# A change to a kernel

A Trainium2 kernel in raw Bass. Each change is traced through the code before it is run; then its result is given, and at the end why.

## The inputs

From the reference program:

~~~python
kernel_name = 'mk_conv_preact_d4_conv_nchw16_r4_77368a'
~~~

The reference program's inputs, by name, type and shape:

~~~text
x: float32 [8, 16, 128, 128]
L0_conv_w_experts: float32 [3, 16, 16, 3, 3]
L0_conv_bias: float32 [16]
L0_conv_fc_w: float32 [3, 16]
L0_conv_fc_b: float32 [3]
L1_conv_weight: float32 [16, 1, 3, 3]
L3_conv_w1: float32 [64, 128]
L3_conv_w2: float32 [64, 64]
L3_conv_w3: float32 [64, 64]
L3_conv_w4: float32 [64, 64]
L3_conv_w5: float32 [64, 64]
~~~

## The kernel

This version passes the check below. Parts that the changes do not touch are left out, as marked.

~~~python
from contextlib import ExitStack
import numpy as np
import concourse.bass as bass
from concourse import mybir
F32 = mybir.dt.float32
F32R = mybir.dt.float32r
ALU = mybir.AluOpType
ACT = mybir.ActivationFunctionType
AX = mybir.AxisListType
B, C, H, W = 8, 16, 128, 128
R = 8
K = H // R
P = R * C
N = K * W
Q = 4
KB = K // Q
CH = KB * W
EXPERTS = 3
HID = 64
M = P // 32
BOX = 17
RAD = BOX // 2
PITCH = W + BOX
EPS = 1e-5
WIN = 2 * R * C // 4
ORDER = (0, 2, 1, 3)
LAYERS = 4
CONSTS = {}
def _constants():
    r, c = np.divmod(np.arange(P), C)
    dr = r[None, :] - r[:, None]
    same = c[None, :] == c[:, None]
    row = np.arange(P) // C % 4
    o, oc = np.divmod(np.arange(2 * C), C)
    early = [("group", (c[None, :] // 2 == c[:, None] // 2) / (2 * R)),
             ("chan", same / R),
             ("neg_half", np.full((P, 1), -0.5)),
             ("tap_mask", np.stack([np.arange(2)[None, :] == row[:, None] - kh for kh in range(3)], 1)),
             ("ones", np.ones((P, P)))]
    channel = [("spread", np.arange(C)[:, None] == c[None, :])]
    late = [("ident", np.eye(P))]
    for kh in range(3):
        late.append((f"tap{kh}", (c[:, None] == oc[None, :]) & (row[:, None] == o[None, :] + kh)))
    late += [("box_above", same & (dr <= 0)), ("box_own", same), ("box_below", same & (dr >= 0))]
    f = np.arange(P) % HID
    late.append(("fold", (f // 32 * 8 + f % 8)[:, None] == np.arange(C)[None, :]))
    tables = []
    for n, parts in enumerate((early, channel, late)):
        at, cols = 0, []
# ... lines 50 to 57 left out
def build(nc, x, w_experts, conv_bias, fc_w, fc_b, w_depth, w1, w2, w3, w4, w5, con_early, con_channel, con_late, out):
    with ExitStack() as ctx:
        def sb(name, shape, dtype=F32):
            return ctx.enter_context(nc.sbuf_tensor(name, shape, dtype))
        def pb(name, shape):
            return ctx.enter_context(nc.psum_tensor(name, shape, F32))
        def sem(name):
            return ctx.enter_context(nc.semaphore(name))
        def const(name, rows=None):
            table, at, n = CONSTS[name]
            return tables[table][0:rows or tables[table].shape[0], at:at + n]
        xs = sb("xs", [P, B * N])
        y0 = sb("y0", [P, K, W + 2])
# ... lines 71 to 74 left out
        box_sum = sb("box_sum", [P, K + 2, PITCH])
        y3 = box_sum[:, 1:K + 1, 0:W + 2]
        near_sum = sb("near_sum", [P, K, W])
        stack = [sb(f"stack{m}", [P, K, W]) for m in range(M)]
        box_mat = sb("box_mat", [P, 3, P])
        u = sb("u", [P, M, CH])
        g = sb("g", [P, M, CH])
        g_last = sb("g_last", [P, M, CH])
        u_flat = u[:, :, :].rearrange("p m n -> p (m n)")
        g_flat = g[:, :, :].rearrange("p m n -> p (m n)")
        con0 = sb("con0", list(con_early.shape))
        NAT = 4 * P
        CHANNEL = con_channel.shape[1]
        LATE = con_late.shape[1]
        wc_in = u_flat[0:C, NAT + CHANNEL:NAT + CHANNEL + EXPERTS * C * 9].rearrange("c (n t) -> c n t", t=9)
        w1raw = g_flat[:, LATE:LATE + P]
        w5raw = g_flat[0:HID, LATE + P:LATE + 2 * P].rearrange("p (a b) -> p a b", b=HID)
        w1eff = g_flat[:, LATE + 2 * P:LATE + 2 * P + C]
        small = g_flat[:, LATE + 2 * P + C:]
        wd_in, bias_in, fcb_in = small[0:C, 0:9], small[0:C, 9:10], small[0:1, 10:10 + EXPERTS]
        tables = [con0[:, :], u_flat[0:C, NAT:NAT + CHANNEL], g_flat[:, 0:LATE]]
        wnat = u_flat[:, 0:NAT].rearrange("p (m n) -> p m n", n=P)
        wc = sb("wc", [P, EXPERTS, C, 9])
        wmix = sb("wmix", [P, 2, C * 9])
        t0 = sb("t0", [P, 3, 2 * C])
        tpart = sb("tpart", [P, 2, 3, 2 * C])
        wd = sb("wd", [P, 9])
        t1 = sb("t1", [P, 3, 2 * C])
        bias0 = sb("bias0", [P, 1])
        fcT = sb("fcT", [C, EXPERTS])
        fcb = sb("fcb", [P, EXPERTS])
        wT = sb("wT", [P, 4, P])
        w5T = sb("w5T", [P, 2, 32])
        bn = [sb(f"bn{k}", [P, Q, 6]) for k in range(4)]
        stat = sb("stat", [P, 4, 9])
        ms = [stat[:, k, 0:2] for k in range(4)]
        gs = [stat[:, k, 2:5] for k in range(4)]
        nv = [stat[:, k, 5:7] for k in range(4)]
        st = [stat[:, k, 7:9] for k in range(4)]
        pooled = sb("pooled", [C, 1])
        fcp = sb("fcp", [C, EXPERTS])
        logit = sb("logit", [P, EXPERTS])
        nmax = sb("nmax", [P, 1])
        ex = sb("ex", [P, EXPERTS + 1])
        route = sb("route", [P, EXPERTS])
        pz = pb("pz", [P, M, CH])
        pc = pb("pc", [P, 2, CH])
        po = pb("po", [P, CH])
        psm = pb("psm", [P, 512])
        s_early = sem("s_early")
        s_channel = sem("s_channel")
        s_late = sem("s_late")
        s_weights = sem("s_weights")
        x_loaded = sem("x_loaded")
        zeroed = sem("zeroed")
        setup_dve = sem("setup_dve")
        setup_pe = sem("setup_pe")
        setup_pool = sem("setup_pool")
# ... lines 133 to 147 left out
        win1_in = sem("win1_in")
        stack_in = [sem(f"stack_in{h}") for h in range(2)]
        conv_mm = [sem(f"conv_mm{k}") for k in range(3)]
        conv_evac = [sem(f"conv_evac{k}") for k in range(3)]
# ... lines 152 to 156 left out
        folded = sem("folded")
        z_mm = sem("z_mm")
        relu_done = sem("relu_done")
        clip_done = sem("clip_done")
        exp_done = sem("exp_done")
        g_written = sem("g_written")
        out_mm = sem("out_mm")
        out_evac = sem("out_evac")
        out_stored = sem("out_stored")
        xv = x.rearrange("b c (k r) w -> b r c k w", r=R)
        ov = out.rearrange("b c (k r) w -> b r c k w", r=R)
        def sample(i, j=None):
            if j is None:
                return xs[:, bass.ds(i * N, N)]
            return xs[:, bass.ds(i * N + j * CH, CH)]
        def blocks(t, j):
            return t[:, j * KB:(j + 1) * KB, :]
        def rows2(c):
            return y2[:, BOX:BOX + K * PITCH].rearrange("p (k w) -> p k w", w=PITCH)[:, c * KB:(c + 1) * KB, 0:W]
        def own_rows(t, c):
            return t[:, 1 + c * KB:1 + (c + 1) * KB, :]
        STAT = Q + 5
        NORM = 2
        ROUTE = 6
        MIX = 5
        SPREAD = 5
        WIN0 = 14 * 16
        WIN1 = 12 * 16
        LOAD = 16
        STACK = 10 * 16
        Y0 = 8
        def zn(j, q, l, m):
            return j * (Q * LAYERS * M) + (q * LAYERS + l) * M + m + 1
        def clips(j, q):
            return (1, 3) if isinstance(j, int) and (j == B - 1 or j == B - 2 and q == 0) else ()
        def carried(j, q):
            return isinstance(j, int) and j == B - 1 and q < Q - 1
        def steps(j, q, l, m, counted):
            n = sum(LAYERS * len(counted(i, p)) for i in range(j + 1) for p in range(Q) if (i, p) < (j, q))
            c = counted(j, q)
            return n + l * len(c) + c.index(m) + 1
        def clip_n(j, q, l, m):
            return steps(j, q, l, m, clips)
        def relu_n(j, q, l, m):
            if not isinstance(j, int):
                return zn(j, q, l, m)
            return steps(j, q, l, m, lambda i, p: [a for a in range(M) if a not in clips(i, p)])
        def elus(l):
            return g_last if l == LAYERS - 1 else g
        def pair_banks(i, k, n):
            return pz[:, 2:4, :] if isinstance(i, int) and (i, k, n) in ((0, 0, 1), (0, 1, 1), (1, 0, 1)) else pc
        def chunk_bank(i, c):
            if isinstance(i, int) and i == 0:
                return pz[:, c, :] if c < 2 else pc[:, c - 2, :]
            return pc[:, c % 2, :]
        def loaded(i):
            return LOAD if isinstance(i, int) and i == 0 else LOAD * (i + 2)
        def has(i):
            return not isinstance(i, int) or 0 <= i < B
        def part_before(t, p):
            if p:
                return t - 1, p - 1
            return None if isinstance(t, int) and t == 1 else (t - 2, Q - 1)
        def rounds(eng, one):
            one(1)
            with eng.Fori(2, B - 3) as t:
                one(t)
            for t in range(B - 3, B + 1):
                one(t)
        def spread(eng, i):
            eng.wait_ge(mix_step, i * MIX + MIX)
            if not (isinstance(i, int) and i == 0):
                eng.wait_ge(conv_mm[0], 2 * i)
            mixed = wmix[:, 0, :].rearrange("p (o a b) -> p a b o", a=3, b=3)
            mask = const("tap_mask").rearrange("p (a r) -> p a r", a=3)
            for kh in range(3):
                part = tpart[:, kh - 1, :, :] if kh else t0[:, :, :]
                eng.tensor_tensor(
                    part.rearrange("p b (r o) -> p b r o", o=C),
                    mixed[:, kh, :, :].unsqueeze(2).to_broadcast([P, 3, 2, C]),
                    mask[:, kh, :].unsqueeze(1).unsqueeze(3).to_broadcast([P, 3, 2, C]), ALU.mult).then_inc(spread_step, 1)
            eng.wait_ge(spread_step, i * SPREAD + 2)
            eng.tensor_tensor(t0[:, :, :], t0[:, :, :], tpart[:, 0, :, :], ALU.add).then_inc(spread_step, 1)
            eng.wait_ge(spread_step, i * SPREAD + 4)
            eng.tensor_tensor(t0[:, :, :], t0[:, :, :], tpart[:, 1, :, :], ALU.add).then_inc(spread_step, 1)
        def around(y, win, h, last):
            a, b = h * WIN, WIN - h * WIN
            lo, hi = h * K // 2, (h + 1) * K // 2
            first, end = max(lo, 1), min(hi, K - 1)
            if last:
                return [(win[1][b + 3 * C:b + 4 * C, lo:end], y[0:C, lo + 1:end + 1])]
            return [(win[0][b:b + WIN, lo:hi], y[C:5 * C, lo:hi]),
                    (win[1][a:a + WIN, lo:hi], y[3 * C:7 * C, lo:hi]),
                    (win[0][a + C:a + WIN, lo:hi], y[0:3 * C, lo:hi]),
                    (win[0][a:a + C, first:hi], y[7 * C:P, first - 1:hi - 1]),
                    (win[1][b:b + 3 * C, lo:hi], y[5 * C:P, lo:hi])]
        def windows0(eng, i, halves, last):
            for h in halves:
                eng.wait_ge(y0_written, Y0 * i + Y0 // 2 * (h + 1))
                for dst, rows in around(y0, win0, h, False):
                    eng.dma_start(dst, rows).then_inc(win0_in, 16)
                dst, rows = ((win0[1][3 * C:4 * C, K - 1:K], y0[6 * C:7 * C, K - 1:K]) if h else
                             (win0[0][0:C, 0:1], y0[C:2 * C, 0:1]))
                eng.dma_start(dst, rows).then_inc(win0_in, 16)
            if last:
                eng.wait_ge(y0_written, Y0 * i + Y0)
                for h in range(2):
                    for dst, rows in around(y0, win0, h, True):
                        eng.dma_start(dst, rows).then_inc(win0_in, 16)
        def windows1(eng, i, halves, last):
            for h in halves:
                eng.wait_ge(y1_written, 2 * i + h + 1)
                for dst, rows in around(y1, win1, h, False):
                    eng.dma_start(dst, rows).then_inc(win1_in, 16)
            if last:
                eng.wait_ge(y1_written, 2 * i + 2)
                for h in range(2):
                    for dst, rows in around(y1, win1, h, True):
                        eng.dma_start(dst, rows).then_inc(win1_in, 16)
        def stacks(eng, i, h):
            eng.wait_ge(near_rows, Q * i + 2 * h + 2)
            if not (isinstance(i, int) and i == 0):
                eng.nop(nofuse=True)
                eng.wait_ge(z_mm, zn(i - 1, 2 * h + 1, 0, M - 1))
                eng.nop(nofuse=True)
            lo, hi = h * K // 2, (h + 1) * K // 2
            up, down = max(lo, 1), max(lo - 1, 0)
            for m in range(M):
                a, b = max(2 * m - 1, 0), min(2 * m + 3, R)
                at = C * (a - 2 * m + 1)
                eng.dma_start(stack[m][at:at + C * (b - a), lo:hi], near_sum[C * a:C * b, lo:hi]).then_inc(stack_in[h], 16)
                eng.dma_start(stack[m][4 * C:6 * C, lo:hi], y3[2 * C * m:2 * C * m + 2 * C, lo:hi, 1:W + 1]).then_inc(stack_in[h], 16)
            eng.dma_start(stack[0][0:C, up:hi], near_sum[7 * C:P, up - 1:hi - 1]).then_inc(stack_in[h], 16)
            eng.dma_start(stack[3][3 * C:4 * C, down:hi - 1], near_sum[0:C, down + 1:hi]).then_inc(stack_in[h], 16)
        block = ctx.enter_context(nc.Block())
        @block.sync
        def _(sp):
            def load(i):
                sp.dma_start(xs[:, bass.ds(i * N, N)].rearrange("p (k w) -> p k w", w=W), xv[i]).then_inc(x_loaded, 16)
            def load_rows(i, first, end):
                sp.dma_start(xs[first * C:end * C, i * N:(i + 1) * N].rearrange("p (k w) -> p k w", w=W),
                             xv[i][first:end]).then_inc(x_loaded, 16)
            load(0)
            sp.dma_start(tables[0], con_early).then_inc(s_early, 16)
            def store(j):
                sp.wait_ge(out_evac, Q * j + Q)
                sp.dma_start(ov[j] if isinstance(j, int) else ov[bass.ds(j, 1)].rearrange("b r c k w -> (b r) c k w"),
                             xs[:, bass.ds(j * N, N)].rearrange("p (k w) -> p k w", w=W)).then_inc(out_stored, 16)
            def one(t):
                if has(t - 2):
                    store(t - 2)
                if has(t + 1):
                    sp.wait_ge(conv_mm[1], 2 * (t + 1))
                    sp.nop(nofuse=True)
                    windows1(sp, t + 1, range(2), True)
                first = isinstance(t, int) and t == 1
                if first:
                    sp.wait_ge(x_loaded, loaded(4))
                    load(5)
                if has(t + 2):
                    sp.wait_ge(conv_mm[0], 2 * (t + 2))
                    sp.nop(nofuse=True)
                    windows0(sp, t + 2, range(2), True)
                if has(t):
                    stacks(sp, t, 0)
                    stacks(sp, t, 1)
                if first:
                    sp.wait_ge(x_loaded, loaded(5))
                    load(6)
                    sp.wait_ge(x_loaded, loaded(6))
                    load(7)
            sp.wait_ge(x_loaded, LOAD)
            sp.dma_start(tables[2], con_late).then_inc(s_late, 16)
            load_rows(1, 0, R // 2)
            sp.wait_ge(zeroed, N_ZEROED)
            windows0(sp, 0, (0,), True)
            load_rows(1, R // 2, R)
            sp.wait_ge(x_loaded, LOAD * 3)
            load(2)
            windows1(sp, 0, (0,), True)
            sp.wait_ge(conv_mm[0], 2)
            windows0(sp, 1, (0,), True)
            sp.wait_ge(x_loaded, loaded(2))
            load(3)
            sp.wait_ge(conv_mm[0], 4)
            windows0(sp, 2, range(2), True)
            sp.wait_ge(conv_mm[1], 2)
            windows1(sp, 1, (0,), True)
            stacks(sp, 0, 0)
            sp.wait_ge(x_loaded, loaded(3))
            load(4)
            rounds(sp, one)
            store(B - 1)
            sp.wait_ge(out_stored, B * LOAD)
        @block.gpsimd
        def _(pool):
            pool.memset(wnat[:, :, :], 0.0).then_inc(zeroed, 1)
            pool.memset(w5T[:, :, :], 0.0).then_inc(zeroed, 1)
            pool.memset(win1[0][:, 0, :], 0.0).then_inc(zeroed, 1)
            pool.memset(win1[1][:, K - 1, :], 0.0).then_inc(zeroed, 1)
            for at in (0, W + 1):
                pool.memset(y1[:, :, at:at + 1], 0.0).then_inc(zeroed, 1)
            pool.memset(y2[:, :], 0.0).then_inc(zeroed, 1)
            pool.memset(box_sum[:, 0, :], 0.0).then_inc(zeroed, 1)
            pool.memset(box_sum[:, K + 1, :], 0.0).then_inc(zeroed, 1)
            pool.memset(stack[0][:, 0, :], 0.0).then_inc(zeroed, 1)
            pool.memset(stack[3][:, K - 1, :], 0.0).then_inc(zeroed, 1)
            pool.wait_ge(zeroed, N_ZEROED)
            pool.wait_ge(s_early, 16)
            def scales(i, k):
                pool.wait_ge(stat_step[k], i * STAT + STAT)
                if k < 2 and not (isinstance(i, int) and i == 0):
                    pool.wait_ge((y0_written, y1_written)[k], (Y0, 2)[k] * i)
                pool.tensor_tensor(st[k][:, 0:1], nv[k][:, 1:2], const("neg_half"), ALU.pow).then_inc(norm_step[k], 1)
                pool.wait_ge(norm_step[k], i * NORM + 1)
                pool.nop(nofuse=True)
                pool.tensor_scalar(st[k][:, 1:2], gs[k][:, 0:1], st[k][:, 0:1], -1.0, ALU.mult, ALU.mult).then_inc(norm_step[k], 1)
            def mix(i):
                n = MIX * i
                src = [wc[:, e, :, :].rearrange("p o t -> p (o t)") for e in range(EXPERTS)]
                pool.wait_ge(route_step, i * ROUTE + ROUTE)
                pool.nop(nofuse=True)
                pool.tensor_scalar(wmix[:, 0, :], src[0], route[:, 0:1], None, ALU.mult).then_inc(mix_step, 1)
                for e in range(1, EXPERTS):
                    if e > 1:
                        pool.wait_ge(mix_step, n + 2 * e - 1)
                        pool.nop(nofuse=True)
                    pool.tensor_scalar(wmix[:, 1, :], src[e], route[:, e:e + 1], None, ALU.mult).then_inc(mix_step, 1)
                    pool.wait_ge(mix_step, n + 2 * e)
                    pool.tensor_tensor(wmix[:, 0, :], wmix[:, 0, :], wmix[:, 1, :], ALU.add).then_inc(mix_step, 1)
            def normal2(i, c):
                if c == 0:
                    pool.wait_ge(norm_step[2], i * NORM + NORM)
                    pool.wait_ge(box_rows, Q * i)
                rows = rows2(c)
                one, two = (st[2][:, n:n + 1].unsqueeze(2).to_broadcast([P, KB, W]) for n in range(2))
                pool.tensor_tensor(rows, sample(i, c).rearrange("p (k w) -> p k w", w=W), one, ALU.mult).then_inc(y2_scaled, 1)
                pool.wait_ge(y2_scaled, Q * i + c + 1 - Q)
                pool.tensor_tensor(rows, rows, two, ALU.add).then_inc(y2_written, 1)
            def edges3(i):
                pool.wait_ge(conv_mm[2], Q * i + Q)
                pool.nop(nofuse=True)
                for at in (0, W + 1):
                    pool.memset(y3[:, :, at:at + 1], 0.0).then_inc(y3_edges, 1)
            def near_sums(i, c):
                if c == 0:
                    for h in range(2):
                        pool.wait_ge(stack_in[h], STACK * i)
                pool.wait_ge(y3_edges, 2 * i + 2)
                pool.wait_ge(y3_written, 2 * i + c // 2 + 1)
                y, o = blocks(y3, c), blocks(near_sum, c)
                pool.tensor_tensor(o, y[:, :, 0:W], y[:, :, 1:W + 1], ALU.add).then_inc(near_pairs_done, 1)
                pool.wait_ge(near_pairs_done, Q * i + c - 1)
                if isinstance(i, int) and i == 0 and c == 2:
                    pool.wait_ge(near_rows, 2)
                pool.tensor_tensor(o, o, y[:, :, 2:W + 2], ALU.add).then_inc(near_rows, 1)
            def one(t):
                if has(t + 1):
                    scales(t + 1, 1)
                if has(t + 2):
                    mix(t + 2)
                    spread(pool, t + 2)
                if has(t):
                    edges3(t)
                    scales(t, 3)
                    for c in range(Q):
                        near_sums(t, c)
                if has(t + 3):
                    scales(t + 3, 0)
                if has(t + 1):
                    scales(t + 1, 2)
                    for c in range(Q):
                        normal2(t + 1, c)
# ... lines 430 to 451 left out
        def _(act):
# ... lines 453 to 459 left out
            for p in range(2):
                act.dma_start(w1raw[p * HID:(p + 1) * HID, :], w1).then_inc(s_weights, 16)
                act.dma_start(w5raw[:, p, :], w5).then_inc(s_weights, 16)
            act.wait_ge(zeroed, 1)
            for p in range(2):
                for l, w in enumerate((w2, w3, w4)):
                    act.dma_start(wnat[p * HID:(p + 1) * HID, 1 + l, p * HID:(p + 1) * HID], w).then_inc(s_weights, 16)
            def normal0(i, c):
                if c == 0:
                    act.wait_ge(norm_step[0], i * NORM + NORM)
                    if not (isinstance(i, int) and i == 0):
                        act.wait_ge(win0_in, WIN0 * i)
                act.activation(blocks(y0, c)[:, :, 1:W + 1], sample(i, c).rearrange("p (k w) -> p k w", w=W), ACT.Identity,
                               bias=st[0][:, 1:2], scale=st[0][:, 0:1]).then_inc(y0_written, 1)
                if c % 2:
                    rows = slice((c - 1) * KB, (c + 1) * KB)
                    act.wait_ge(y0_written, Y0 * i + 2 * c)
                    act.copy(y0[:, rows, 0:1], y0[:, rows, 2:3]).then_inc(y0_written, 1)
                    act.copy(y0[:, rows, W + 1:W + 2], y0[:, rows, W - 1:W]).then_inc(y0_written, 1)
            def normal1(i, half):
                if half == 0:
                    act.wait_ge(norm_step[1], i * NORM + NORM)
                    if not (isinstance(i, int) and i == 0):
                        act.wait_ge(win1_in, WIN1 * i)
                rows = slice(half * K // 2, (half + 1) * K // 2)
                act.activation(y1[:, rows, 1:W + 1], sample(i).rearrange("p (k w) -> p k w", w=W)[:, rows, :], ACT.Abs,
                               bias=st[1][:, 1:2], scale=st[1][:, 0:1]).then_inc(y1_written, 1)
            def softmax_exp(i):
                act.wait_ge(route_step, i * ROUTE + 4)
                act.activation(ex[:, 0:EXPERTS], logit[:, :], ACT.Exp, bias=nmax[:, 0:1],
                               accum_out=ex[:, EXPERTS:EXPERTS + 1]).then_inc(route_exp, 1)
            def elu(j, q, l):
                def relu(m):
                    act.wait_ge(z_mm, zn(j, q, l, m))
                    act.activation(u[:, m, :], pz[:, m, :], ACT.Relu, scale=-1.0, bias=0.0).then_inc(relu_done, 1)
                def exp(m):
                    if m in clips(j, q):
                        act.wait_ge(clip_done, clip_n(j, q, l, m))
                        act.activation(u[:, m, :], u[:, m, :], ACT.Exp).then_inc(exp_done, 1)
                    else:
                        act.wait_ge(relu_done, relu_n(j, q, l, m))
                        act.activation(u[:, m, :], u[:, m, :], ACT.Exp, scale=-1.0).then_inc(exp_done, 1)
                if clips(j, q):
# ... lines 503 to 507 left out
                    exp(3)
                else:
                    relu(0)
                    for m in range(1, M):
# ... lines 512 to 514 left out
            def one(t):
                first = isinstance(t, int) and t == 1
                for p in range(4):
                    for l in range(LAYERS):
                        at = 4 * p + l
                        elu(t - 1, p, l)
                        if has(t + 1):
                            if at - first in (4, 5):
                                normal1(t + 1, at - first - 4)
                        if has(t + 2):
                            if at == 5 + first:
                                softmax_exp(t + 2)
                            if at in (6, 7, 8, 9):
                                normal0(t + 2, at - 6)
# ... lines 529 to 550 left out
        def _(pe):
            def group_sums(i, k, freed=None):
                pe.wait_ge(stat_step[k], i * STAT + Q + 2)
                if freed:
                    pe.wait_ge(stat_step[freed[1]], freed[0] * STAT + Q + 3)
                last = pe.matmul(psm[:, 16 * k:16 * k + 2], const("group"), ms[k][:, :], start=True, stop=True)
                if k == 0:
                    last = pe.matmul(psm[:, 2:3], const("chan"), ms[k][:, 0:1], start=True, stop=True)
                last.then_inc(sums_mm[k], 1)
            def logits(i):
                pe.wait_ge(route_step, i * ROUTE + 2)
                pe.matmul(psm[:, 8:8 + EXPERTS], const("ones", C), fcp[:, :], start=True, stop=True).then_inc(logits_mm, 1)
            def box_band(i, c, d):
                if d == 0:
# ... lines 565 to 568 left out
                    elif has(i + 1):
                        pe.wait_ge(conv_evac[0], Q * (i + 1) + c + 3)
                    else:
                        pe.wait_ge(conv_evac[1], Q * i + Q)
                    if isinstance(i, int) and i == 0 and c == 0:
# ... lines 574 to 581 left out
            def conv_taps(i, k, n, taps):
                if taps[0] == 0:
# ... lines 584 to 589 left out
                    elif k == 1:
                        if isinstance(i, int) and i == 0:
                            pe.wait_ge(setup_dve, SETUP_DVE)
                        else:
                            pe.wait_ge(conv_evac[2], Q * i)
                        pe.wait_ge(win1_in, WIN1 * i + WIN1)
                    else:
                        if not own:
                            pe.wait_ge(conv_evac[1], Q * i)
                        pe.wait_ge(spread_step, SPREAD * i + SPREAD)
                        pe.wait_ge(win0_in, WIN0 * i + WIN0)
                    pe.nop(nofuse=True)
                mat, win = (t1, win1) if k else (t0, win0)
                for kw in taps:
                    for m in range(4):
                        for h in range(2):
                            rows = slice((m + h) % 2 * WIN, (m + h) % 2 * WIN + WIN)
                            last = pe.matmul(pair_banks(i, k, n)[2 * C * m:2 * C * m + 2 * C, h, :], mat[rows, kw, :],
                                             blocks(win[m // 2], n + 2 * h)[rows, :, kw:kw + W], start=kw == 0, stop=kw == 2)
                if taps[-1] == 2:
                    last.then_inc(conv_mm[k], 1)
            def layer(j, q, l):
                top, bottom = slice(0, HID), slice(HID, P)
                for m in range(M):
                    if l == 0:
                        if q > 0:
                            pe.wait_ge(g_written, zn(j, q - 1, LAYERS - 1, m))
                        elif not (isinstance(j, int) and j == 0):
                            pe.wait_ge(g_written, zn(j - 1, Q - 1, LAYERS - 1, m))
                        if isinstance(j, int) and j == 0 and q == 0 and m % 2 == 0:
                            pe.wait_ge(conv_evac[2 - m], (2, 2 * Q)[m // 2])
                        if m == 0 and q < 2:
                            pe.wait_ge(stack_in[q], STACK * j + STACK)
                        pe.nop(nofuse=True)
                        pe.matmul(pz[:, m, :], wT[0:6 * C, 0, :], blocks(stack[m], q)[0:6 * C],
                                  start=True, stop=True).then_inc(z_mm, 1)
                    else:
                        pe.wait_ge(g_written, zn(j, q, l - 1, m))
                        pe.nop(nofuse=True)
                        for rows, to in ((top, bottom), (bottom, top)) if m % 2 else ((top, top), (bottom, bottom)):
                            last = pe.matmul(pz[to, m, :], wT[rows, l, rows], g[rows, m, :], start=True, stop=True)
                        last.then_inc(z_mm, 1)
            def last_layer(j, q):
                pe.wait_ge(g_written, zn(j, q, LAYERS - 1, M - 1))
                for m in range(M):
                    last = pe.matmul(po[32 * m:32 * m + 32, :], w5T[:, m % 2, :], elus(LAYERS - 1)[:, m, :],
                                     start=True, stop=True)
                last.then_inc(out_mm, 1)
            def one(t):
                first = isinstance(t, int) and t == 1
                for p in range(4):
                    for l in range(LAYERS):
                        at = 4 * p + l
                        layer(t - 1, p, l)
                        if l == 0 and part_before(t, p):
                            last_layer(*part_before(t, p))
                        if has(t):
                            if at == 2:
                                box_band(t, 0, 0)
                                box_band(t, 0, 1)
                            if at == 3:
                                box_band(t, 0, 2)
                                box_band(t, 1, 0)
                            if at == 4:
                                box_band(t, 1, 1)
                            if at == 5:
                                box_band(t, 1, 2)
                                box_band(t, 2, 0)
                            if at == 6:
                                box_band(t, 2, 1)
                                box_band(t, 2, 2)
                            if at == 7:
                                box_band(t, 3, 0)
                                box_band(t, 3, 1)
                            if at == 8:
                                box_band(t, 3, 2)
                        if has(t + 1):
                            if first and at < 2:
                                conv_taps(t + 1, 0, at, range(3))
                            elif at == 0:
                                conv_taps(t + 1, 0, 1, (2,))
                            if at == 9:
                                conv_taps(t + 1, 1, 0, (0, 1))
                            if at == 10:
                                conv_taps(t + 1, 1, 0, (2,))
                            if at == 11:
                                conv_taps(t + 1, 1, 1, (0, 1))
                            if at == 12:
                                conv_taps(t + 1, 1, 1, (2,))
                        if has(t + 2):
                            if at == 13:
                                conv_taps(t + 2, 0, 0, (0, 1))
                            if at == 14:
                                conv_taps(t + 2, 0, 0, (2,))
                            if at == 15:
                                conv_taps(t + 2, 0, 1, (0, 1))
                        if at == 3 + first and has(t + 1):
                            group_sums(t + 1, 1)
                        if at == 4 + first and has(t + 2):
                            logits(t + 2)
                        if at == 9 and has(t):
                            group_sums(t, 3)
                        if at == 10 and has(t + 3):
                            group_sums(t + 3, 0)
                        if at == 14 and has(t + 1):
                            group_sums(t + 1, 2)
            def spread_channels():
                pe.wait_ge(s_channel, 16 * N_CHANNEL_DMA)
                pe.matmul(pc[:, 0, 0:EXPERTS * C * 9], const("spread", C), wc_in[:, :, :].rearrange("c n t -> c (n t)"),
                          start=True, stop=True)
                pe.matmul(pc[:, 0, 500:509], const("spread", C), wd_in[:, :], start=True, stop=True)
                pe.matmul(pc[:, 0, 510:511], const("spread", C), bias_in[:, :], start=True, stop=True)
                pe.matmul(pc[:, 0, 440:440 + EXPERTS], const("ones", 1), fcb_in[:, :], start=True, stop=True).then_inc(setup_pe, 1)
# ... lines 703 to 706 left out
            pe.wait_ge(s_late, 16)
            pe.wait_ge(setup_dve, 3)
            for n in range(4):
                last = pe.transpose(pz[:, :, :].rearrange("p a n -> p (a n)")[:, n * P:(n + 1) * P], wnat[:, n, :], const("ident"))
            last.then_inc(setup_pe, 1)
            pe.matmul(po[:, 16:16 + C], w5raw[:, :, :].rearrange("k p c -> k (p c)"), const("fold", HID),
                      start=True, stop=True).then_inc(setup_pe, 1)
            conv_taps(0, 0, 0, range(3))
# ... lines 715 to 722 left out
            group_sums(0, 2)
            conv_taps(1, 0, 0, range(3))
            conv_taps(1, 0, 1, range(3))
            for c in range(Q):
                for d in range(3):
                    box_band(0, c, d)
                if c == 1:
                    group_sums(1, 1)
            group_sums(0, 3)
            group_sums(3, 0)
            conv_taps(1, 1, 0, range(3))
            conv_taps(1, 1, 1, range(3))
            group_sums(1, 2)
            rounds(pe, one)
            last_layer(B - 1, Q - 1)
        @block.vector
        def _(dve):
            def setup_natural():
                dve.wait_ge(s_weights, 16 * N_WEIGHT_DMA)
                dve.wait_ge(zeroed, 2)
                dve.tensor_reduce(w1eff[:, :], w1raw[:, :].rearrange("p (c e) -> p c e", e=8), AX.X, ALU.add).then_inc(setup_dve, 1)
                dve.wait_ge(setup_dve, 2)
                for p in range(2):
                    half = slice(p * HID, (p + 1) * HID)
                    for at in range(p * C, p * C + 3 * C, C):
                        dve.tensor_copy(wnat[half, 0, at:at + C], w1eff[half, :])
                    last = dve.tensor_scalar(wnat[half, 0, (4 + p) * C:(5 + p) * C], w1eff[half, :], -1.0, None, ALU.mult)
                last.then_inc(setup_dve, 1)
            def setup_channels():
                dve.wait_ge(setup_pe, 1)
                dve.tensor_copy(wc[:, :, :, :].rearrange("p n o t -> p (n o t)"), pc[:, 0, 0:EXPERTS * C * 9])
                dve.tensor_copy(wd[:, :], pc[:, 0, 500:509])
                dve.tensor_copy(bias0[:, :], pc[:, 0, 510:511])
                dve.tensor_copy(fcb[:, :], pc[:, 0, 440:440 + EXPERTS]).then_inc(setup_dve, 1)
            def setup_transposed():
                dve.wait_ge(setup_pe, 2)
                dve.tensor_copy(wT[:, :, :].rearrange("p m n -> p (m n)"), pz[:, 0, :]).then_inc(setup_dve, 1)
                dve.wait_ge(setup_pe, 3)
                for p in range(2):
                    for odd in range(2):
                        at = C * (p ^ odd)
                        last = dve.tensor_scalar(w5T[p * HID:(p + 1) * HID, odd, at:at + C], po[p * HID:(p + 1) * HID, 16:16 + C],
                                                 0.025, None, ALU.mult)
                    last.then_inc(setup_dve, 1)
            def setup_depthwise():
                dve.wait_ge(s_late, 16)
                for kh in range(3):
                    for kw in range(3):
                        if kh:
                            dve.wait_ge(setup_dve, 4 + 3 * kh + kw)
                            dve.scalar_tensor_tensor(out=t1[:, kw, :], in0=const(f"tap{kh}"), scalar=wd[:, 3 * kh + kw:3 * kh + kw + 1],
                                                     in1=t1[:, kw, :], op0=ALU.mult, op1=ALU.add).then_inc(setup_dve, 1)
                        else:
                            dve.tensor_scalar(t1[:, kw, :], const("tap0"), wd[:, kw:kw + 1], None, ALU.mult).then_inc(setup_dve, 1)
            def chunk_stats(i, k, c):
                if k == 0:
                    if c == 0:
                        dve.wait_ge(x_loaded, loaded(i))
                else:
                    dve.wait_ge(conv_evac[k - 1], Q * i + (ORDER.index(c) if k < 3 else c) + 1)
                dve.nop(nofuse=True)
                dve.bn_stats(bn[k][:, c, :], sample(i, c)).then_inc(stat_step[k], 1)
            def merge_stats(i, k):
                dve.wait_ge(stat_step[k], i * STAT + Q)
                dve.nop(nofuse=True)
                dve.bn_aggr(ms[k][:, :], bn[k][:, :, :].rearrange("p q s -> p (q s)")).then_inc(stat_step[k], 1)
                dve.wait_ge(stat_step[k], i * STAT + Q + 1)
                dve.scalar_tensor_tensor(out=ms[k][:, 1:2], in0=ms[k][:, 0:1], scalar=ms[k][:, 0:1], in1=ms[k][:, 1:2],
                                         op0=ALU.mult, op1=ALU.add).then_inc(stat_step[k], 1)
            def group_var(i, k):
                n = 3 if k == 0 else 2
                dve.wait_ge(sums_mm[k], i + 1)
                dve.tensor_copy(gs[k][:, 0:n], psm[:, 16 * k:16 * k + n]).then_inc(stat_step[k], 1)
                dve.wait_ge(stat_step[k], i * STAT + Q + 3)
                dve.scalar_tensor_tensor(out=nv[k][:, 0:1], in0=gs[k][:, 0:1], scalar=gs[k][:, 0:1], in1=gs[k][:, 1:2],
                                         op0=ALU.mult, op1=ALU.subtract).then_inc(stat_step[k], 1)
                dve.wait_ge(stat_step[k], i * STAT + Q + 4)
                dve.tensor_scalar(nv[k][:, 1:2], nv[k][:, 0:1], -1.0, EPS, ALU.mult, ALU.add).then_inc(stat_step[k], 1)
            def pool_features(i):
                dve.wait_ge(norm_step[0], i * NORM + NORM)
                dve.tensor_scalar(pooled[:, :], gs[0][0:C, 2:3], st[0][0:C, 0:1], st[0][0:C, 1:2], ALU.mult, ALU.add).then_inc(route_step, 1)
                dve.wait_ge(route_step, i * ROUTE + 1)
                dve.tensor_scalar(fcp[:, :], fcT[:, :], pooled[:, 0:1], None, ALU.mult).then_inc(route_step, 1)
            def softmax_in(i):
                dve.wait_ge(logits_mm, i + 1)
                dve.tensor_tensor(logit[:, :], psm[:, 8:8 + EXPERTS], fcb[:, :], ALU.add).then_inc(route_step, 1)
                dve.wait_ge(route_step, i * ROUTE + 3)
                dve.tensor_reduce(nmax[:, :], logit[:, :], AX.X, ALU.max, negate=True).then_inc(route_step, 1)
            def route_out(i):
                dve.wait_ge(route_exp, i + 1)
                dve.reciprocal(nmax[:, :], ex[:, EXPERTS:EXPERTS + 1]).then_inc(route_step, 1)
                dve.wait_ge(route_step, i * ROUTE + 5)
                dve.tensor_scalar(route[:, :], ex[:, 0:EXPERTS], nmax[:, 0:1], None, ALU.mult).then_inc(route_step, 1)
            def evacuate(i, k, c):
                if k < 2:
                    dve.wait_ge(conv_mm[k], 2 * i + c % 2 + 1)
                    o = pair_banks(i, k, c % 2)[:, c // 2, :]
                else:
                    dve.wait_ge(conv_mm[k], Q * i + c + 1)
                    o = chunk_bank(i, c)
# ... lines 823 to 825 left out
                elif k == 1:
                    ins = dve.tensor_tensor(sample(i, c), o, sample(i, c), ALU.add)
                else:
                    ins = dve.scalar_tensor_tensor(out=sample(i, c), in0=o, scalar=1.0 / (BOX * BOX), in1=sample(i, c),
                                                   op0=ALU.mult, op1=ALU.add)
                ins.then_inc(conv_evac[k], 1)
            def elu(j, q, l):
                def clip(m):
                    dve.wait_ge(z_mm, zn(j, q, l, m))
                    dve.tensor_scalar(u[:, m, :], pz[:, m, :], 0.0, None, ALU.min).then_inc(clip_done, 1)
                def join(l, m, q=q):
                    dve.wait_ge(exp_done, zn(j, q, l, m))
                    dve.scalar_tensor_tensor(out=elus(l)[:, m, :], in0=u[:, m, :], scalar=-1.0, in1=pz[:, m, :],
                                             op0=ALU.add, op1=ALU.max).then_inc(g_written, 1)
                if not clips(j, q):
# ... lines 841 to 845 left out
                elif q > 0 and carried(j, q - 1):
                    join(LAYERS - 1, 3, q - 1)
                clip(1)
                join(l, 0)
                join(l, 1)
                clip(3)
                join(l, 2)
                if l == LAYERS - 1 and not carried(j, q):
                    join(l, 3)
            def output(j, q):
                dve.wait_ge(out_mm, Q * j + q + 1)
                dve.tensor_tensor(sample(j, q), po[:, :], sample(j, q), ALU.add).then_inc(out_evac, 1)
            def box_scan(i, c):
                if c == 0:
                    if not (isinstance(i, int) and i == 0):
                        dve.wait_ge(conv_mm[2], Q * i)
                        for h in range(2):
                            dve.wait_ge(stack_in[h], STACK * i)
                dve.wait_ge(y2_written, Q * i + c + 1)
                n = KB * PITCH
                dve.tensor_tensor_scan(own_rows(box_sum, c).rearrange("p k w -> p (k w)"), y2[:, c * n + BOX:(c + 1) * n + BOX],
                                       y2[:, c * n:(c + 1) * n], 0.0, ALU.add, ALU.subtract).then_inc(box_rows, 1)
            def normal3(i, h):
                if h == 0:
                    dve.wait_ge(norm_step[3], i * NORM + NORM)
                rows = slice(h * K // 2, (h + 1) * K // 2)
                dve.tensor_scalar(y3[:, rows, 1:W + 1], sample(i).rearrange("p (k w) -> p k w", w=W)[:, rows, :], st[3][:, 0:1],
                                  st[3][:, 1:2], ALU.mult, ALU.add).then_inc(y3_written, 1)
            def normal2_first():
                dve.wait_ge(norm_step[2], NORM)
                dve.wait_ge(zeroed, N_ZEROED)
                for c in range(Q):
                    dve.tensor_scalar(rows2(c), sample(0, c).rearrange("p (k w) -> p k w", w=W), st[2][:, 0:1], st[2][:, 1:2],
                                      ALU.mult, ALU.add).then_inc(y2_written, 1)
            def near_first():
                normal3(0, 0)
                normal3(0, 1)
                dve.wait_ge(y3_edges, 2)
                dve.wait_ge(y3_written, 2)
                for c in range(2):
                    y, o = blocks(y3, c), blocks(near_sum, c)
                    dve.tensor_tensor(o, y[:, :, 0:W], y[:, :, 1:W + 1], ALU.add).then_inc(near_pairs_first, 1)
                    dve.wait_ge(near_pairs_first, c + 1)
                    dve.tensor_tensor(o, o, y[:, :, 2:W + 2], ALU.add).then_inc(near_rows, 1)
# ... lines 890 to 977 left out
            def evacuate_pair(i, k, n):
                for c in (n, n + 2):
                    evacuate(i, k, c)
            def stats_of(i, k, chunks):
                for c in chunks:
                    chunk_stats(i, k, c)
# ... lines 984 to 994 left out
            for d, side in enumerate(("above", "own", "below")):
                last = dve.tensor_copy(box_mat[:, d, :], const(f"box_{side}"))
            last.then_inc(matrices, 1)
            evacuate_pair(0, 0, 0)
            stats_of(0, 1, (0, 2))
# ... lines 1000 to 1051 left out
SETUP_DVE = 6 + 9
N_ZEROED = 11
N_CHANNEL_DMA = 6
N_WEIGHT_DMA = 4 + 6
_INS = ["x", "L0_conv_w_experts", "L0_conv_bias", "L0_conv_fc_w", "L0_conv_fc_b", "L1_conv_weight",
        "L3_conv_w1", "L3_conv_w2", "L3_conv_w3", "L3_conv_w4", "L3_conv_w5"]
def kernel(**inputs):
# ... lines 1059 to 1064 left out
    for name, a in given.items():
        arrays[f"in_{name}_dram"] = a
        args.append(nc.dram_tensor(f"in_{name}_dram", a.shape, mybir.dt.from_np(a.dtype), kind="ExternalInput").ap())
    args.append(nc.dram_tensor("out_0_dram", (B, C, H, W), F32, kind="ExternalOutput").ap())
# ... lines 1069 to 1072 left out
~~~

## The check

Each version is built for the chip and then run in the instruction-level simulator with its race detector on. The run must end, and the outputs must be finite and agree with the reference within bounds. A version can fail by a data race, a semaphore race, a deadlock, NaN or inf, wrong values, a read of memory that it has not written, or a refusal by the build. The simulator fills memory that was never written with NaN and refuses most reads of bytes that still belong to an earlier tile.

## Change 1, to the kernel above

~~~diff
--- before.py
+++ after.py
@@ -104,7 +104,7 @@
         fcT = sb("fcT", [C, EXPERTS])
         fcb = sb("fcb", [P, EXPERTS])
         wT = sb("wT", [P, 4, P])
-        w5T = sb("w5T", [P, 2, 32])
+        w5T = sb("w5T", [P, 32])
         bn = [sb(f"bn{k}", [P, Q, 6]) for k in range(4)]
         stat = sb("stat", [P, 4, 9])
         ms = [stat[:, k, 0:2] for k in range(4)]
@@ -183,7 +183,7 @@
         WIN0 = 14 * 16
         WIN1 = 12 * 16
         LOAD = 16
-        STACK = 10 * 16
+        STACK = 14 * 16
         Y0 = 8
         def zn(j, q, l, m):
             return j * (Q * LAYERS * M) + (q * LAYERS + l) * M + m + 1
@@ -283,11 +283,12 @@
             up, down = max(lo, 1), max(lo - 1, 0)
             for m in range(M):
                 a, b = max(2 * m - 1, 0), min(2 * m + 3, R)
-                at = C * (a - 2 * m + 1)
-                eng.dma_start(stack[m][at:at + C * (b - a), lo:hi], near_sum[C * a:C * b, lo:hi]).then_inc(stack_in[h], 16)
-                eng.dma_start(stack[m][4 * C:6 * C, lo:hi], y3[2 * C * m:2 * C * m + 2 * C, lo:hi, 1:W + 1]).then_inc(stack_in[h], 16)
+                top, bottom = C * (a - 2 * m + 1), C * (b - 2 * m)
+                eng.dma_start(stack[m][top:3 * C, lo:hi], near_sum[C * a:C * (2 * m + 2), lo:hi]).then_inc(stack_in[h], 16)
+                eng.dma_start(stack[m][3 * C:5 * C, lo:hi], y3[2 * C * m:2 * C * m + 2 * C, lo:hi, 1:W + 1]).then_inc(stack_in[h], 16)
+                eng.dma_start(stack[m][5 * C:5 * C + bottom, lo:hi], near_sum[2 * C * m:C * b, lo:hi]).then_inc(stack_in[h], 16)
             eng.dma_start(stack[0][0:C, up:hi], near_sum[7 * C:P, up - 1:hi - 1]).then_inc(stack_in[h], 16)
-            eng.dma_start(stack[3][3 * C:4 * C, down:hi - 1], near_sum[0:C, down + 1:hi]).then_inc(stack_in[h], 16)
+            eng.dma_start(stack[3][7 * C:P, down:hi - 1], near_sum[0:C, down + 1:hi]).then_inc(stack_in[h], 16)
         block = ctx.enter_context(nc.Block())
         @block.sync
         def _(sp):
@@ -351,7 +352,7 @@
         @block.gpsimd
         def _(pool):
             pool.memset(wnat[:, :, :], 0.0).then_inc(zeroed, 1)
-            pool.memset(w5T[:, :, :], 0.0).then_inc(zeroed, 1)
+            pool.memset(w5T[:, :], 0.0).then_inc(zeroed, 1)
             pool.memset(win1[0][:, 0, :], 0.0).then_inc(zeroed, 1)
             pool.memset(win1[1][:, K - 1, :], 0.0).then_inc(zeroed, 1)
             for at in (0, W + 1):
@@ -620,19 +621,17 @@
                             pe.wait_ge(conv_evac[2 - m], (2, 2 * Q)[m // 2])
                         if m == 0 and q < 2:
                             pe.wait_ge(stack_in[q], STACK * j + STACK)
-                        pe.nop(nofuse=True)
-                        pe.matmul(pz[:, m, :], wT[0:6 * C, 0, :], blocks(stack[m], q)[0:6 * C],
-                                  start=True, stop=True).then_inc(z_mm, 1)
                     else:
                         pe.wait_ge(g_written, zn(j, q, l - 1, m))
-                        pe.nop(nofuse=True)
-                        for rows, to in ((top, bottom), (bottom, top)) if m % 2 else ((top, top), (bottom, bottom)):
-                            last = pe.matmul(pz[to, m, :], wT[rows, l, rows], g[rows, m, :], start=True, stop=True)
-                        last.then_inc(z_mm, 1)
+                    pe.nop(nofuse=True)
+                    for rows, to in ((top, bottom), (bottom, top)) if m % 2 else ((top, top), (bottom, bottom)):
+                        src = g[rows, m, :] if l else blocks(stack[m], q)[rows]
+                        last = pe.matmul(pz[to, m, :], wT[rows, l, rows], src, start=True, stop=True)
+                    last.then_inc(z_mm, 1)
             def last_layer(j, q):
                 pe.wait_ge(g_written, zn(j, q, LAYERS - 1, M - 1))
                 for m in range(M):
-                    last = pe.matmul(po[32 * m:32 * m + 32, :], w5T[:, m % 2, :], elus(LAYERS - 1)[:, m, :],
+                    last = pe.matmul(po[32 * m:32 * m + 32, :], w5T[:, :], elus(LAYERS - 1)[:, m, :],
                                      start=True, stop=True)
                 last.then_inc(out_mm, 1)
             def one(t):
@@ -744,9 +743,9 @@
                 dve.wait_ge(setup_dve, 2)
                 for p in range(2):
                     half = slice(p * HID, (p + 1) * HID)
-                    for at in range(p * C, p * C + 3 * C, C):
+                    for at in range(5 * C * p, 5 * C * p + 3 * C, C):
                         dve.tensor_copy(wnat[half, 0, at:at + C], w1eff[half, :])
-                    last = dve.tensor_scalar(wnat[half, 0, (4 + p) * C:(5 + p) * C], w1eff[half, :], -1.0, None, ALU.mult)
+                    last = dve.tensor_scalar(wnat[half, 0, (3 + p) * C:(4 + p) * C], w1eff[half, :], -1.0, None, ALU.mult)
                 last.then_inc(setup_dve, 1)
             def setup_channels():
                 dve.wait_ge(setup_pe, 1)
@@ -759,11 +758,8 @@
                 dve.tensor_copy(wT[:, :, :].rearrange("p m n -> p (m n)"), pz[:, 0, :]).then_inc(setup_dve, 1)
                 dve.wait_ge(setup_pe, 3)
                 for p in range(2):
-                    for odd in range(2):
-                        at = C * (p ^ odd)
-                        last = dve.tensor_scalar(w5T[p * HID:(p + 1) * HID, odd, at:at + C], po[p * HID:(p + 1) * HID, 16:16 + C],
-                                                 0.025, None, ALU.mult)
-                    last.then_inc(setup_dve, 1)
+                    dve.tensor_scalar(w5T[p * HID:(p + 1) * HID, C * p:C * p + C], po[p * HID:(p + 1) * HID, 16:16 + C],
+                                      0.025, None, ALU.mult).then_inc(setup_dve, 1)
             def setup_depthwise():
                 dve.wait_ge(s_late, 16)
                 for kh in range(3):
~~~

### Trace

1. The hunks in order.
 - `w5T` goes from `[P, 2, 32]` to `[P, 32]`, so SBUF shrinks.
 - `STACK` goes from 10*16 to 14*16; it is the target for `stack_in[0]` and `stack_in[1]`.
 - `stacks` issues three DMAs per m instead of two, at new partitions of `stack[m]`, and its last edge DMA moves to `stack[3][7*C:P]`.
 - The `w5T` memset loses an index.
 - `layer` handles l == 0 with the same half-split matmul pair as l > 0, and `last_layer` uses one `w5T`.
 - `setup_natural` moves columns of `wnat[:, 0]`.
 - `setup_transposed` writes `w5T` once per p.

2. Does the increment count match `STACK`? Per call, M*3 = 12 DMAs plus two edge DMAs give 14, each adding 16, so 224 = 14*16. The printed waits on `stack_in` (`layer`, `near_sums`, `box_scan`) all use `STACK`. For i = 1, `near_sums` waits 224 on both, and `layer` with j = 1 waits 448. For the last sample, j = 7, it waits 1792 = 8*224, which eight calls deliver. The call for (0, 1) is not in the printed lines, but it must go through the same function, because `rounds` starts at t = 1 and SP issues only `stacks(sp, 0, 0)` before it. Counts agree.

3. Partition layout of the stack, C = 16.
 - m = 0: a = 0, b = 3, top = 16, bottom = 48. `stack[0][16:48]` takes `near_sum[0:32]`, `[48:80]` takes `y3[0:32]`, `[80:128]` takes `near_sum[0:48]`. The edge DMA fills `[0:16]` from `near_sum[112:128]`, one k earlier.
 - m = 1: a = 1, b = 5, top = 0, bottom = 48. `[0:48]` takes `near_sum[16:64]`, `[48:80]` takes `y3[32:64]`, `[80:128]` takes `near_sum[32:80]`.
 - m = 3: a = 5, b = 8, top = 0, bottom = 32. `[0:48]` takes `near_sum[80:128]`, `[48:80]` takes `y3[96:128]`, `[80:112]` takes `near_sum[96:128]`. The edge DMA fills `[112:128]` from `near_sum[0:16]`, one k later.
 Sizes match on both sides in every case, and nothing overlaps.
 The meaning: partitions 0:48 hold near rows 2m-1, 2m, 2m+1; 48:64 hold row 2m; 64:80 hold row 2m+1; 80:128 hold near rows 2m, 2m+1, 2m+2.

4. The matmul now reads partitions 96:128, which it did not read before. Are all of them written at every k?
 - `stack[0][0:16]` misses k = 0 (`up = max(lo, 1)`). `pool.memset(stack[0][:, 0, :], 0.0)` covers it.
 - `stack[3][112:128]` gets k 0:7 from h = 0 and 7:15 from h = 1. k = 15 comes from `pool.memset(stack[3][:, K - 1, :], 0.0)`, which spans all 128 partitions.
 - Slab k = 7 of `stack[3]` arrives only with h = 1. It is read at q = 1 (k 4 to 7), and `if m == 0 and q < 2: pe.wait_ge(stack_in[q], ...)` waits on `stack_in[1]` there.
 The memsets precede the DMAs: SP waits `zeroed` at `N_ZEROED`. For h = 1, `near_rows` reaches 4 only through pool additions placed after pool's own `zeroed` wait. No NaN source remains.

5. Do the weights match that layout? For p = 0, `range(0, 48, 16)` writes columns 0, 16 and 32, and the negative copy sits at 48:64. For p = 1, `range(80, 128, 16)` writes 80, 96 and 112, and the negative copy sits at 64:80. Each half of `wnat[:, 0]` therefore has entries only in its own 64 columns, and the rest stays at the memset zero. The transpose makes `wT[rows, 0, rows]` the complete block for one half, so dropping the off-diagonal blocks loses nothing. Three near rows minus the centre row is the same sum as the old columns 0:48 with 64:80 and 16:64 with 80:96. The eight writes are disjoint, and `last.then_inc` still adds one per function.

6. Half order for odd m: layer 0 used to keep the halves in place, and layers 1 to 3 swapped three times, hence the second `w5T` plane. Layer 0 now swaps too. Row 2m goes bottom after l = 0, top after l = 1, bottom after l = 2, top after l = 3. Even m never swaps. After four layers every m has row 2m on top, so one plane suffices: p = 0 at columns 0:16, p = 1 at 16:32. `po[32*m : 32*m+32]` then holds row 2m followed by row 2m+1, the order of `sample`. Values agree.

7. Setup counters: `setup_transposed` adds one for `wT` and one per p, three in all, as before. With two from `setup_natural` and one from `setup_channels` the six in `SETUP_DVE = 6 + 9` holds. Pool still makes 11 increments on `zeroed`, `w5T` second, so `dve.wait_ge(zeroed, 2)` keeps its meaning.

8. Matmul legality and the l == 0 pair: `wT[64:128]` and `blocks(stack[m], q)[64:128]` start at partition 64 together, and `pz[to, m, :]` starts at 0 or 64, one 512-column bank. The moving operand is [64, 4, 128] against [64, 512], the same form as the old [96, 4, 128] against [128, 512].
 Could the two different row tiles collide in bank m? The Trainium skill (PSUM) reports a TensorE-TensorE error for different row tiles in one bank and quadrant, while AWS's warning there is worded per bank. These two write quadrants 0-1 and 2-3, and `start=True` clears only the quadrants written, so neither half disturbs the other. The l > 0 matmuls have exactly this geometry.

9. Only the second matmul increments `z_mm`. Is the first one finished by then? The Trainium skill's TensorE page says matmuls start and complete in program order, so ACT's `z_mm` wait covers both halves, and so does `stacks` waiting for `zn(i - 1, 2*h + 1, 0, M - 1)`. One increment per (j, q, l, m) keeps `zn` valid: first trip 1, last 7*64 + 63 + 1 = 512. The bank waits (`g_written`, and `conv_evac` at j = q = 0) and the `nop` still precede both matmuls.

10. Reuse of the sources: `near_sum` now has two readers per m, all within the 224 count. `near_sums` at c == 0 waits for both halves before overwriting, and `box_scan` waits the same before writing the buffer that `y3` aliases. Sample i+1's DMAs on `stack_in[h]` begin only after a `z_mm` value that itself required sample i's full counts on both semaphores, so no partial count of one sample is filled by the next. The h = 1 overwrite of `stack[3]` at k = 7 waits for q = 3 of layer 0, later than its q = 1 read.

11. Partly hidden `elu`, `kernel` and `one` bodies are not needed: their counters and buffer names keep one step per (j, q, l, m). The riskiest new access is the read of `stack[3][112:128]`, closed by the edge DMA, the full-partition memset at K-1, and the `stack_in[1]` wait at q = 1. No fault was found in the layout, the counts, the parity or the ordering; the forecast is a pass.

Verdict before the run: it passes the check (chance of passing: 95 in 100).

### Result

The version passed the check. It also gave the right result on a Trainium2 chip.

## Why change 1 passed

A near version failed with a data race:

~~~text
RaceCondition: Single-core race (core 0)
READ(stack3) without proper synchronization with prior op WRITE(stack3) that updates stack_in1 to 1792, but this READ only waited on stack_in1 >= 1568. The prior op is SDMA packets on HWDGE queue of SP (qSPDynamicHW) engines 0,1,2,3,4,5,6,7,8,9,10,11,12,13,14,15 (#412 on engine 0).
Prior Instruction I-511 :  SP DMACopy out=[dt.float32@stack3_set+230272:[[2048, 16], [1, 1024]]] in=[dt.float32@near_sum_set+1024:[[2048, 16], [1, 1024]]] queue=qSPDynamicHW mode=Copy oob_is_err=True cce_op=AluOpType.bypass single_packet=False ant_dge_precooked=False  update:S[stack_in1]+=16
[cut]
~~~

From that version to this one:

~~~diff
--- before.py
+++ after.py
@@ -620,6 +620,6 @@
                         if isinstance(j, int) and j == 0 and q == 0 and m % 2 == 0:
                             pe.wait_ge(conv_evac[2 - m], (2, 2 * Q)[m // 2])
-                        if m == 0 and q % 2 == 0:
-                            pe.wait_ge(stack_in[q // 2], STACK * j + STACK)
+                        if m == 0 and q < 2:
+                            pe.wait_ge(stack_in[q], STACK * j + STACK)
                     else:
                         pe.wait_ge(g_written, zn(j, q, l - 1, m))
~~~

The riskiest place is plane k = 7 of `stack[3]`. Its partitions 112:128 are written not by `stacks(..., 0)` but by the h = 1 call: there `down` is 7, so the edge DMA into `stack[3][7*C:P, down:hi - 1]` fills k 7:15. The matmuls of q = 1 read k 4:8, so they need both `stack_in[0]` and `stack_in[1]`. The line `if m == 0 and q < 2: pe.wait_ge(stack_in[q], STACK * j + STACK)` waits on `stack_in[1]` at q = 1, before those reads.

The near version waited on `stack_in[q // 2]` at q = 0 and 2, so in sample 7 q = 1 ran with `stack_in[1]` known only from the previous sample. The message fits: offset 230272 is partition 112, k = 7, with 16 partitions and 8 planes, from `near_sum` k = 8 on. 1792 is 8*224, so the write belongs to sample 7, and the reader had waited for 1568 = 7*224. The message is cut before naming the reader; likely it is the q = 1 matmul on `stack[3]`.

The deciding rule comes from the code and the message: a read must wait for the full count of the semaphore its writer raises, unless something else already orders it after that write. The passing kernel has the same `q < 2` line. The chip result covers this version; the near version on a chip is not run.

The trace in hindsight. The forecast was right. Step 4 decided it: it found that slab k = 7 of `stack[3]` arrives only with h = 1, is read at q = 1, and is held by the `stack_in[1]` wait there; the near version's message confirms exactly that pair of facts. Recounted against the code, 14 DMAs per call, 224, 1792, the `po` row parity, 6 and 11 setup counts and 512 all agree. Step 2 rests on an unprinted call for (0, 1), and step 11 on hidden bodies. The result settles that the unprinted call exists, since the waits on `stack_in[1]` were met, and the chip run shows the half-split layer-0 matmuls give the right result.

To carry over. When a copy into a staging buffer is split into halves but shifts by one plane, check which half's semaphore covers the boundary plane, and that the first reader of that plane waits on it, not only on its own half's semaphore.
